# A change to a kernel

A Trainium2 kernel in Tile for eight cores. Each change is traced through the code before it is run; then its result is given, and at the end why.

## The inputs

From the reference program:

~~~python
kernel_name = 'mk_seq_preln_d1_jaxref_r4_40e712'
~~~

The reference program's inputs, by name, type and shape, before any split over the cores:

~~~text
L0_attn_x: bfloat16 [8, 512, 256]
L0_attn_ln1_w: bfloat16 [256]
L0_attn_ln1_b: bfloat16 [256]
L0_attn_q_w: bfloat16 [64, 256]
L0_attn_q_b: bfloat16 [64]
L0_attn_k_w: bfloat16 [64, 256]
L0_attn_k_b: bfloat16 [64]
L0_attn_v_w: bfloat16 [256, 256]
L0_attn_v_b: bfloat16 [256]
L0_attn_o_w: bfloat16 [256, 256]
L0_attn_o_b: bfloat16 [256]
L0_attn_ln2_w: bfloat16 [256]
L0_attn_ln2_b: bfloat16 [256]
L0_attn_f1_w: bfloat16 [1024, 256]
L0_attn_f1_b: bfloat16 [1024]
L0_attn_f2_w: bfloat16 [256, 1024]
L0_attn_f2_b: bfloat16 [256]
L0_ffn_W_fc: bfloat16 [1024, 256]
L0_ffn_ln_w: bfloat16 [1024]
L0_ffn_ln_b: bfloat16 [1024]
L0_ffn_W_proj: bfloat16 [256, 1024]
~~~

## The kernel

This version passes the check below. Lines that stand in the diff are not repeated here, as marked.

~~~python
import concourse.bass as bass
import concourse.tile as tile
from concourse import mybir
from concourse.masks import make_identity
FP = mybir.dt.float32
BF = mybir.dt.bfloat16
ACT = mybir.ActivationFunctionType
ALU = mybir.AluOpType
AX = mybir.AxisListType
PSUM = bass.MemoryType.PSUM
GROUP = [list(range(8))]
EPS = 1e-5
CORES = ("core_a", "core_b", "hbm")
def input_shard_spec():
    return {
        "L0_attn_x": (CORES, None, None),
        "L0_attn_f1_w": (CORES, None),
        "L0_attn_f1_b": (CORES,),
        "L0_attn_f2_w": (None, CORES),
        "L0_ffn_W_fc": (CORES, None),
        "L0_ffn_W_proj": (None, CORES),
        "L0_ffn_ln_w": (CORES,),
        "L0_ffn_ln_b": (CORES,),
    }
def kernel(tc, ins, outs):
    nc = tc.nc
    with (
        tc.tile_pool(name="const", bufs=1) as cp,
        tc.tile_pool(name="work", bufs=2) as wp,
        tc.tile_pool(name="ptr", bufs=2, space=PSUM) as ptr,
        tc.tile_pool(name="pmm", bufs=4, space=PSUM) as pmm,
# ... lines 32 to 97 stand in the diff
    w12f = cp.tile([128, 8, 257], FP, name="w12f")
    m2f = cp.tile([128, 260], FP, name="m2f")
    w34f = cp.tile([128, 8, 260], FP, name="w34f")
# ... lines 101 to 392 stand in the diff
~~~

## The check

Each version is built for the chip and then run in the instruction-level simulator with its race detector on. The run must end, and the outputs must be finite and agree with the reference within bounds. A version can fail by a data race, a semaphore race, a deadlock, NaN or inf, wrong values, a read of memory that it has not written, or a refusal by the build. The simulator fills memory that was never written with NaN and refuses most reads of bytes that still belong to an earlier tile. Tile gives a tile its slot at its first write; tiles of one tag take their slots in the order in which the code first writes them, while other ready work may be reordered; a deadlock over slots is found when the kernel is built.

## Change 1, to the kernel above

~~~diff
--- before.py
+++ after.py
@@ -32,66 +32,88 @@
         tc.tile_pool(name="psm", bufs=2, space=PSUM) as psm,
     ):
         body(tc, nc, ins, outs, cp, wp, ptr, pmm, psm)
+class InOrder:
+    def __init__(self, tc, eng):
+        self.tc, self.eng, self.last = tc, eng, None
+    def pin(self, ins):
+        if self.last is not None:
+            self.tc.add_manual_dep(
+                ins.ins, self.last.ins.name,
+                mybir.DependencyInfo(mybir.DependencyClass.NoSync, mybir.DependencyReason.DATA),
+                reason="keep_in_program_order",
+            )
+        self.last = ins
+        return ins
+    def __getattr__(self, name):
+        f = getattr(self.eng, name)
+        def call(*a, **k):
+            return self.pin(f(*a, **k))
+        return call
 def body(tc, nc, ins, outs, cp, wp, ptr, pmm, psm):
     out = outs[0]
     x = ins["L0_attn_x"]
     g = lambda n: ins["L0_attn_" + n]
-    V, S, G, T = nc.vector, nc.scalar, nc.gpsimd, nc.tensor
+    V, S, G, T, Y = (InOrder(tc, e) for e in (nc.vector, nc.scalar, nc.gpsimd, nc.tensor, nc.sync))
+    plan = []
+    def at(t, fn, *a):
+        plan.append((t, len(plan), fn, a))
     ident = cp.tile([128, 128], BF, name="ident")
-    make_identity(nc, ident[:])
+    G.memset(ident[:], 1.0)
+    G.affine_select(out=ident[:], in_=ident[:], compare_op=ALU.is_equal, fill=0.0, base=0,
+                    pattern=[[1, 128]], channel_multiplier=-1)
     nhalf = cp.tile([128, 4], FP, name="nhalf")
     V.memset(nhalf[:], -0.5)
     ones = cp.tile([128, 128], BF, name="ones")
     V.memset(ones[:], 1.0)
     onesf = cp.tile([128, 128], FP, name="onesf")
     V.memset(onesf[:], 1.0)
-    epsr = cp.tile([1, 1], FP, name="epsr")
-    V.memset(epsr[:], 1e-6)
     vt = cp.tile([128, 4, 257], BF, name="vt")
     V.memset(vt[:, :, 256:257], 1.0)
     xs = cp.tile([128, 4, 256], BF, name="xs")
     xsrc = x[0, :, :].rearrange("(c p) d -> p c d", p=128)
-    nc.sync.dma_start(xs[:, 0, :], xsrc[:, 0, :])
-    nc.sync.dma_start(xs[:, 1, :], xsrc[:, 1, :])
+    ow = cp.tile([128, 2, 256], BF, name="ow")
+    vw = cp.tile([128, 2, 256], BF, name="vw")
     qk = cp.tile([128, 256], BF, name="qk")
-    nc.sync.dma_start(qk[0:64, :], g("q_w")[:, :])
-    nc.sync.dma_start(qk[64:128, :], g("k_w")[:, :])
-    ow = cp.tile([128, 2, 256], BF, name="ow")
-    nc.sync.dma_start(ow[:], g("o_w")[:, :].rearrange("(k p) d -> p k d", p=128))
-    vw = cp.tile([128, 2, 256], BF, name="vw")
-    nc.sync.dma_start(vw[:], g("v_w")[:, :].rearrange("(k p) d -> p k d", p=128))
-    nc.sync.dma_start(xs[:, 2:4, :], xsrc[:, 2:4, :])
+    f1n = cp.tile([128, 256], BF, name="f1n")
+    f2n = cp.tile([128, 2, 128], BF, name="f2n")
     fpn = cp.tile([128, 2, 256], BF, name="fpn")
-    nc.sync.dma_start(fpn[:, 0, :], ins["L0_ffn_W_fc"][:, :])
-    nc.sync.dma_start(fpn[:, 1, :].rearrange("p (k h) -> p k h", k=2),
-                      ins["L0_ffn_W_proj"][:, :].rearrange("(k p) h -> p k h", p=128))
-    f1n = cp.tile([128, 256], BF, name="f1n")
-    nc.sync.dma_start(f1n[:], g("f1_w")[:, :])
-    f2n = cp.tile([128, 2, 128], BF, name="f2n")
-    nc.sync.dma_start(f2n[:], g("f2_w")[:, :].rearrange("(k p) h -> p k h", p=128))
     obr = cp.tile([128, 256], BF, name="obr")
-    nc.sync.dma_start(obr[:], g("o_b")[:].unsqueeze(0).to_broadcast([128, 256]))
-    va = cp.tile([128, 7], BF, name="va")
+    f2br = cp.tile([128, 256], BF, name="f2br")
+    va = cp.tile([128, 5], BF, name="va")
+    vo = cp.tile([128, 2], BF, name="vo")
+    vb = cp.tile([128, 7], BF, name="vb")
     def col(t, i, v, n, eng):
         eng.dma_start(t[:, i:i + n], v[:].rearrange("(k p) -> p k", k=n))
     with nc.allow_non_contiguous_dma(reason="vector columns"):
-        col(va, 0, g("ln1_w"), 2, nc.gpsimd)
-        col(va, 2, g("ln1_b"), 2, nc.gpsimd)
-        col(va, 4, g("v_b"), 2, nc.gpsimd)
-        nc.gpsimd.dma_start(va[0:64, 6:7], g("q_b")[:].unsqueeze(1))
-        nc.gpsimd.dma_start(va[64:128, 6:7], g("k_b")[:].unsqueeze(1))
-        vb = cp.tile([128, 7], BF, name="vb")
-        col(vb, 0, g("ln2_w"), 2, nc.sync)
-        col(vb, 2, g("ln2_b"), 2, nc.sync)
-        col(vb, 4, g("f1_b"), 1, nc.sync)
-        col(vb, 5, ins["L0_ffn_ln_w"], 1, nc.sync)
-        col(vb, 6, ins["L0_ffn_ln_b"], 1, nc.sync)
-    f2br = cp.tile([128, 256], BF, name="f2br")
-    nc.sync.dma_start(f2br[:], g("f2_b")[:].unsqueeze(0).to_broadcast([128, 256]))
+        Y.dma_start(xs[:, 0, :], xsrc[:, 0, :])
+        Y.dma_start(ow[:], g("o_w")[:, :].rearrange("(k p) d -> p k d", p=128))
+        Y.dma_start(qk[0:64, :], g("q_w")[:, :])
+        Y.dma_start(qk[64:128, :], g("k_w")[:, :])
+        Y.dma_start(vw[:], g("v_w")[:, :].rearrange("(k p) d -> p k d", p=128))
+        Y.dma_start(xs[:, 1, :], xsrc[:, 1, :])
+        Y.dma_start(xs[:, 2:4, :], xsrc[:, 2:4, :])
+        col(vo, 0, g("v_b"), 2, Y)
+        Y.dma_start(f1n[:], g("f1_w")[:, :])
+        Y.dma_start(f2n[:], g("f2_w")[:, :].rearrange("(k p) h -> p k h", p=128))
+        Y.dma_start(obr[:], g("o_b")[:].unsqueeze(0).to_broadcast([128, 256]))
+        col(vb, 0, g("ln2_w"), 2, Y)
+        col(vb, 2, g("ln2_b"), 2, Y)
+        col(vb, 4, g("f1_b"), 1, Y)
+        Y.dma_start(fpn[:, 0, :], ins["L0_ffn_W_fc"][:, :])
+        Y.dma_start(fpn[:, 1, :].rearrange("p (k h) -> p k h", k=2),
+                    ins["L0_ffn_W_proj"][:, :].rearrange("(k p) h -> p k h", p=128))
+        Y.dma_start(f2br[:], g("f2_b")[:].unsqueeze(0).to_broadcast([128, 256]))
+        col(vb, 5, ins["L0_ffn_ln_w"], 1, Y)
+        col(vb, 6, ins["L0_ffn_ln_b"], 1, Y)
+        col(va, 0, g("ln1_w"), 2, G)
+        col(va, 2, g("ln1_b"), 2, G)
+        G.dma_start(va[0:64, 4:5], g("q_b")[:].unsqueeze(1))
+        G.dma_start(va[64:128, 4:5], g("k_b")[:].unsqueeze(1))
     mask = cp.tile([128, 128], BF, name="mask")
-    G.memset(mask[:], 1.0)
-    G.affine_select(out=mask[:], in_=mask[:], compare_op=ALU.is_ge, fill=0.0, base=0,
-                    pattern=[[1, 128]], channel_multiplier=-1)
+    identf = cp.tile([128, 128], FP, name="identf")
+    def mk_mask():
+        G.affine_select(out=mask[:], in_=ones[:], compare_op=ALU.is_ge, fill=0.0, base=0,
+                        pattern=[[1, 128]], channel_multiplier=-1)
     gs = cp.tile([128, 2], FP, name="gs")
     gr = cp.tile([128, 8, 2], FP, name="gr")
     m1f = cp.tile([128, 257], FP, name="m1f")
@@ -101,292 +123,351 @@
     m1, w12, m2, w34 = (t[:].bitcast(BF) for t in (m1f, w12f, m2f, w34f))
     o = [cp.tile([128, 256], BF, name=f"o{c}") for c in range(4)]
     every = [cp.tile([128, 8, 256], BF, name=f"every{c}") for c in range(4)]
+    vaf = cp.tile([128, 6], FP, name="vaf")
+    vbf = cp.tile([128, 7], FP, name="vbf")
+    qkT = cp.tile([128, 2, 128], BF, name="qkT")
+    woT = cp.tile([128, 2, 256], BF, name="woT")
+    wvo = cp.tile([128, 2, 256], BF, name="wvo")
+    vbo = cp.tile([1, 256], BF, name="vbo")
+    def four(shape, dt, nm, n=4):
+        return [cp.tile(shape, dt, name=f"{nm}{c}") for c in range(n)]
+    xn = four([128, 256], BF, "xn")
+    y0 = four([128, 256], BF, "y0")
+    xf = four([128, 256], BF, "xf")
+    y1 = four([128, 256], FP, "y1")
+    res = four([128, 256], FP, "res")
+    hn = four([128, 256], BF, "hn")
+    x1 = four([128, 256], FP, "x1")
+    x1l = four([128, 256], FP, "x1l")
+    zn = four([128, 256], BF, "zn")
+    xnT = four([128, 2, 128], BF, "xnT")
+    hnT = four([128, 2, 256], BF, "hnT", 2)
+    znT = four([128, 2, 256], BF, "znT", 2)
+    phq = four([64, 128], BF, "phq")
+    phk = four([64, 128], BF, "phk")
+    g1 = four([128, 8, 256], BF, "g1", 2)
+    g2 = four([128, 8, 256], BF, "g2", 2)
+    g2s = four([128, 8, 256], BF, "g2s", 2)
+    mv0 = four([128, 2], FP, "mv0")
+    mv1 = four([128, 2], FP, "mv1")
+    mv2 = four([128, 2], FP, "mv2")
+    tt = four([128, 4], FP, "tt")
+    rs = four([128, 5], FP, "rs")
+    csr = cp.tile([128, 256], FP, name="csr")
+    lbr = cp.tile([128, 256], FP, name="lbr")
     with tc.collective(replica_groups=GROUP, sems=7,
                        shared_outs=[gr[:], w12f[:], w34f[:]] + [e[:] for e in every]) as cc:
         def bcast(i, dst, src):
             inc = cc.remote_dma_broadcast_einops(dst, src, remote_sem=cc.sems[i], repeat="R p f -> S p R f")
+            G.pin(cc.last_trigger)
             cc.wait_inc(cc.sems[i], inc, acquire=[dst])
-        def stats(src):
+        def power(c, i):
+            G.tensor_tensor(rs[c][:, i:i + 1], tt[c][:, i:i + 1], nhalf[:, 0:1], ALU.pow)
+        def stats(src, mv, c, i, m_=1.0, a_=EPS):
             st = wp.tile([128, 6], FP, name="st", bufs=4)
-            mv = wp.tile([128, 2], FP, name="mv", bufs=6)
             V.bn_stats(st[:], src)
             V.bn_aggr(mv[:], st[:])
-            return mv
-        def rstd(var, aff):
-            n = len(aff)
-            t = wp.tile([128, n], FP, name=f"rin{n}", bufs=4)
-            for i, (m_, a_) in enumerate(aff):
-                V.tensor_scalar(t[:, i:i + 1], var, m_, a_, ALU.mult, ALU.add)
-            r = wp.tile([128, n], FP, name=f"rs{n}", bufs=6)
-            G.tensor_tensor(r[:], t[:], nhalf[:, 0:n], ALU.pow)
-            return r
-        def transp(src, dst, copy):
+            V.tensor_scalar(tt[c][:, i:i + 1], mv[:, 1:2], m_, a_, ALU.mult, ALU.add)
+        def va_cast():
+            V.tensor_copy(vaf[:, 0:5], va[:])
+            V.tensor_scalar(vaf[:, 5:6], va[:, 4:5], 1.0, None, ALU.add)
+        def vb_cast():
+            V.tensor_copy(vbf[:], vb[:])
+        def tr2(src):
             p = ptr.tile([128, 2, 128], BF, name="p", tag="tr")
             for k in range(2):
-                T.transpose(p[:, k, :], src[:, k * 128:(k + 1) * 128], ident[:])
-            copy(dst, p[:])
-        vcopy = V.tensor_copy
-        scopy = S.copy
-        qkT = cp.tile([128, 2, 128], BF, name="qkT")
-        qkTw = cp.tile([128, 2, 128], BF, name="qkTw")
-        woT = cp.tile([128, 2, 256], BF, name="woT")
-        wvo = cp.tile([128, 2, 256], BF, name="wvo")
-        wvow = cp.tile([128, 2, 256], BF, name="wvow")
-        vbo = cp.tile([1, 256], BF, name="vbo")
-        vaf = cp.tile([128, 7], FP, name="vaf")
-        qkb = cp.tile([128, 2], FP, name="qkb")
-        def prep_qk():
-            p = ptr.tile([128, 2, 128], BF, name="p", tag="tr")
-            for k in range(2):
-                T.transpose(p[:, k, :], qk[:, k * 128:(k + 1) * 128], ident[:])
-            scopy(qkT[:], p[:])
-            vcopy(vaf[:], va[:])
-            for k in range(2):
-                V.tensor_scalar(qkTw[:, k, :], qkT[:, k, :], vaf[:, k:k + 1], None, ALU.mult)
-            pb = psm.tile([128, 1], FP, name="pb", tag="sm")
-            for k in range(2):
-                T.matmul(pb[:], qkT[:, k, :], va[:, 2 + k:3 + k], start=k == 0, stop=k == 1)
-            V.tensor_tensor(qkb[:, 0:1], pb[:], vaf[:, 6:7], ALU.add)
-            V.tensor_scalar(qkb[:, 1:2], qkb[:, 0:1], 1.0, None, ALU.add)
-        def prep_vo():
-            for k in range(2):
-                p = ptr.tile([128, 2, 128], BF, name="p", tag="tr")
-                for m in range(2):
-                    T.transpose(p[:, m, :], ow[:, m, k * 128:(k + 1) * 128], ident[:])
-                (scopy if k == 0 else vcopy)(woT[:, k, :].rearrange("p (m f) -> p m f", m=2), p[:])
-            pw = pmm.tile([128, 2, 256], FP, name="pw", tag="mm")
+                T.transpose(p[:, k, :], src(k), ident[:])
+            return p
+        st8 = {}
+        def wo_t(k):
+            st8["wo", k] = tr2(lambda m: ow[:, m, k * 128:(k + 1) * 128])
+        def wo_e(k):
+            (S.copy if k == 0 else V.tensor_copy)(woT[:, k, :].rearrange("p (m f) -> p m f", m=2), st8["wo", k][:])
+        def qk_t():
+            st8["qk"] = tr2(lambda k: qk[:, k * 128:(k + 1) * 128])
+        def qk_e():
+            S.copy(qkT[:], st8["qk"][:])
+        def wvo_m():
             for d in range(2):
+                p = st8["wvo", d] = pmm.tile([128, 256], FP, name="pw", tag="mm")
                 for k in range(2):
-                    T.matmul(pw[:, d, :], vw[:, k, d * 128:(d + 1) * 128], woT[:, k, :], start=k == 0, stop=k == 1)
-            scopy(wvo[:], pw[:])
-            for d in range(2):
-                V.tensor_scalar(wvow[:, d, :], wvo[:, d, :], vaf[:, d:d + 1], None, ALU.mult)
-            pb = psm.tile([1, 256], FP, name="pb", tag="sm")
-            for k in range(2):
-                T.matmul(pb[:], va[:, 4 + k:5 + k], woT[:, k, :], start=k == 0, stop=False)
-            for k in range(2):
-                T.matmul(pb[:], va[:, 2 + k:3 + k], wvo[:, k, :], start=False, stop=k == 1)
-            scopy(vbo[:], pb[:])
-        xn = cp.tile([128, 4, 256], BF, name="xn")
-        y0 = cp.tile([128, 4, 256], BF, name="y0")
-        xf = cp.tile([128, 4, 256], BF, name="xf")
-        y1 = cp.tile([128, 4, 256], FP, name="y1")
-        res = cp.tile([128, 4, 256], FP, name="res")
-        hn = cp.tile([128, 4, 256], BF, name="hn")
-        x1 = cp.tile([128, 4, 256], FP, name="x1")
-        zn = cp.tile([128, 4, 256], BF, name="zn")
-        xnT = [cp.tile([128, 2, 128], BF, name=f"xnT{c}") for c in range(4)]
-        hnT = [cp.tile([128, 2, 256], BF, name=f"hnT{c}") for c in range(2)]
-        znT = [cp.tile([128, 2, 256], BF, name=f"znT{c}") for c in range(2)]
-        phq = [cp.tile([64, 128], BF, name=f"phq{c}") for c in range(4)]
-        phk = [cp.tile([64, 128], BF, name=f"phk{c}") for c in range(4)]
-        g1 = [cp.tile([128, 8, 256], BF, name=f"g1{c}") for c in range(2)]
-        g2 = [cp.tile([128, 8, 256], BF, name=f"g2{c}") for c in range(2)]
-        g2s = [cp.tile([128, 8, 256], BF, name=f"g2s{c}") for c in range(2)]
-        def front_ln(c):
-            mv = stats(xs[:, c, :])
-            r = rstd(mv[:, 1:2], [(1.0, EPS), (1.0 + EPS, EPS * EPS)])
-            V.tensor_scalar(xn[:, c, :], xs[:, c, :], mv[:, 0:1], r[:, 1:2], ALU.subtract, ALU.mult)
-            V.tensor_scalar(y0[:, c, :], xs[:, c, :], mv[:, 0:1], r[:, 0:1], ALU.subtract, ALU.mult)
-        def front_t(c):
-            transp(xn[:, c, :], xnT[c][:], scopy)
-        def front_qk(c):
-            pq = pmm.tile([128, 128], FP, name="pq", tag="mm")
-            for k in range(2):
-                T.matmul(pq[:], qkTw[:, k, :], xnT[c][:, k, :], start=k == 0, stop=k == 1)
-            e = wp.tile([128, 128], BF, name="e")
-            S.activation(e[:], pq[:], ACT.Exp, bias=qkb[:, 0:1])
-            V.tensor_scalar(e[:], e[:], 1.0, None, ALU.min)
-            V.scalar_tensor_tensor(phq[c][:], pq[0:64, :], qkb[0:64, 1:2], e[0:64, :], ALU.add, ALU.max)
-            V.scalar_tensor_tensor(phk[c][:], pq[64:128, :], qkb[64:128, 1:2], e[64:128, :], ALU.add, ALU.max)
-        def front_v(c):
-            pv = pmm.tile([128, 256], FP, name="pv", tag="mm")
-            for k in range(2):
-                T.matmul(pv[:], xnT[c][:, k, :], wvow[:, k, :], start=k == 0, stop=False)
-            T.matmul(pv[:], ones[0:1, 0:128], vbo[:], start=False, stop=True)
-            scopy(vt[:, c, 0:256], pv[:])
-        def adds(c):
-            G.tensor_tensor(y0[:, c, :], y0[:, c, :], obr[:], ALU.add)
-            G.tensor_tensor(xf[:, c, :], xs[:, c, :], f2br[:], ALU.add)
-        def attn(c):
-            ps = pmm.tile([128, 4, 128], FP, name="ps", tag="mm")
-            sc = wp.tile([128, 4, 128], BF, name="sc")
-            for j in range(c + 1):
+                    T.matmul(p[:], vw[:, k, d * 128:(d + 1) * 128], woT[:, k, :], start=k == 0, stop=k == 1)
+        def wvo_e():
+            S.copy(wvo[:, 0, :], st8["wvo", 0][:])
+            V.tensor_copy(wvo[:, 1, :], st8["wvo", 1][:])
+        def vbo_m():
+            pb = st8["vbo"] = psm.tile([1, 256], FP, name="pb", tag="sm")
+            for k in range(2):
+                T.matmul(pb[:], vo[:, k:k + 1], woT[:, k, :], start=k == 0, stop=k == 1)
+        def vbo_e():
+            S.copy(vbo[:], st8["vbo"][:])
+        def ln0(c):
+            stats(xs[:, c, :], mv0[c], c, 0, 1.0 + EPS, EPS * EPS)
+            V.tensor_scalar(tt[c][:, 1:2], mv0[c][:, 1:2], EPS, None, ALU.add)
+        def xn_(c):
+            V.tensor_scalar(xn[c][:], xs[:, c, :], mv0[c][:, 0:1], rs[c][:, 0:1], ALU.subtract, ALU.mult)
+        def y0_(c):
+            V.tensor_scalar(rs[c][:, 4:5], mv0[c][:, 0:1], rs[c][:, 1:2], -1.0, ALU.mult, ALU.mult)
+            S.activation(y0[c][:], xs[:, c, :], ACT.Identity, bias=rs[c][:, 4:5], scale=rs[c][:, 1:2])
+        def y0_add(c):
+            G.tensor_tensor(y0[c][:], y0[c][:], obr[:], ALU.add)
+        def xf_add(c):
+            G.tensor_tensor(xf[c][:], xs[:, c, :], f2br[:], ALU.add)
+        def xn_t(c):
+            st8["xn", c] = tr2(lambda k: xn[c][:, k * 128:(k + 1) * 128])
+        def xn_e(c):
+            p = st8["xn", c]
+            V.tensor_scalar(xnT[c][:, 0, :], p[:, 0, :], vaf[:, 0:1], vaf[:, 2:3], ALU.mult, ALU.add)
+            S.activation(xnT[c][:, 1, :], p[:, 1, :], ACT.Identity, bias=vaf[:, 3:4], scale=vaf[:, 1:2])
+        def qk_m(c):
+            pq = st8["pq", c] = pmm.tile([128, 128], FP, name="pq", tag="mm")
+            for k in range(2):
+                T.matmul(pq[:], qkT[:, k, :], xnT[c][:, k, :], start=k == 0, stop=k == 1)
+        def exp_(c):
+            pq = st8["pq", c]
+            e = st8["e", c] = wp.tile([128, 128], BF, name="e")
+            S.activation(e[:], pq[:], ACT.Exp, bias=vaf[:, 4:5])
+            z = st8["z", c] = wp.tile([128, 128], BF, name="z")
+            S.activation(z[:], pq[:], ACT.Identity, bias=vaf[:, 5:6])
+        def phi_(c):
+            e, z = st8["e", c], st8["z", c]
+            V.scalar_tensor_tensor(phq[c][:], e[0:64, :], 1.0, z[0:64, :], ALU.min, ALU.max)
+            V.scalar_tensor_tensor(phk[c][:], e[64:128, :], 1.0, z[64:128, :], ALU.min, ALU.max)
+        def v_m(c):
+            p = st8["pv", c] = pmm.tile([128, 256], FP, name="pv", tag="mm")
+            for k in range(2):
+                T.matmul(p[:], xnT[c][:, k, :], wvo[:, k, :], start=k == 0, stop=False)
+            T.matmul(p[:], ones[0:1, 0:128], vbo[:], start=False, stop=True)
+        def v_e(c):
+            S.copy(vt[:, c, 0:256], st8["pv", c][:])
+        def sc_m(c):
+            ps = st8["ps", c] = pmm.tile([128, 4, 128], FP, name="ps", tag="mm")
+            for j in range(c, -1, -1):
                 T.matmul(ps[:, j, :], phk[j][:], phq[c][:], start=True, stop=True)
+        def sc_e(c):
+            ps = st8["ps", c]
+            sc = st8["sc", c] = wp.tile([128, 4, 128], BF, name="sc")
             V.tensor_tensor(sc[:, c, :], ps[:, c, :], mask[:], ALU.mult)
             if c:
-                scopy(sc[:, 0:c, :], ps[:, 0:c, :])
-            pa = pmm.tile([128, 257], FP, name="pa", tag="mm")
+                S.copy(sc[:, 0:c, :], ps[:, 0:c, :])
+        def av_m(c):
+            sc = st8["sc", c]
+            pa = st8["pa", c] = pmm.tile([128, 257], FP, name="pa", tag="mm")
             for j in range(c + 1):
                 T.matmul(pa[:], sc[:, j, :], vt[:, j, :], start=j == 0, stop=j == c)
-            den = wp.tile([128, 1], FP, name="den")
-            V.tensor_scalar(den[:], pa[:, 256:257], 1e-6, None, ALU.add)
-            rd = wp.tile([128, 1], FP, name="rd")
-            V.reciprocal(rd[:], den[:])
-            V.scalar_tensor_tensor(y1[:, c, :], pa[:, 0:256], rd[:], y0[:, c, :], ALU.mult, ALU.add)
+        def y1_(c):
+            pa = st8["pa", c]
+            d = wp.tile([128, 2], FP, name="den")
+            V.tensor_scalar(d[:, 0:1], pa[:, 256:257], 1e-6, None, ALU.add)
+            V.reciprocal(d[:, 1:2], d[:, 0:1])
+            V.scalar_tensor_tensor(y1[c][:], pa[:, 0:256], d[:, 1:2], y0[c][:], ALU.mult, ALU.add)
         def ln2(c):
-            mv = stats(y1[:, c, :])
-            r = rstd(mv[:, 1:2], [(1.0, EPS)])
-            G.tensor_tensor(res[:, c, :], xf[:, c, :], y1[:, c, :], ALU.add)
-            V.tensor_scalar(hn[:, c, :], y1[:, c, :], mv[:, 0:1], r[:, 0:1], ALU.subtract, ALU.mult)
-            transp(hn[:, c, :], hnT[c // 2][:, :, (c % 2) * 128:(c % 2 + 1) * 128], scopy)
-        vbf = cp.tile([128, 7], FP, name="vbf")
-        def gamma_send():
-            V.tensor_reduce(gs[:], fpn[:], axis=AX.X, op=ALU.add, apply_absolute_value=True)
-            bcast(0, gr[:], gs[:])
-        def prep_f12():
-            vcopy(vbf[:], vb[:])
-            p = ptr.tile([128, 2, 128], BF, name="p", tag="tr")
-            for k in range(2):
-                T.transpose(p[:, k, :], f1n[:, k * 128:(k + 1) * 128], ident[:])
-            f1u = wp.tile([128, 2, 128], BF, name="f1u")
-            scopy(f1u[:], p[:])
-            for k in range(2):
-                V.tensor_scalar(m1[:, k * 128:(k + 1) * 128], f1u[:, k, :], vbf[:, k:k + 1], None, ALU.mult)
+            stats(y1[c][:], mv1[c], c, 2)
+        def res_(c):
+            G.tensor_tensor(res[c][:], xf[c][:], y1[c][:], ALU.add)
+        def hn_(c):
+            V.tensor_scalar(hn[c][:], y1[c][:], mv1[c][:, 0:1], rs[c][:, 2:3], ALU.subtract, ALU.mult)
+        def hn_t(c):
+            st8["hn", c] = tr2(lambda k: hn[c][:, k * 128:(k + 1) * 128])
+        def hn_e(c):
+            S.copy(hnT[c // 2][:, :, (c % 2) * 128:(c % 2 + 1) * 128], st8["hn", c][:])
+        def f1_t():
+            st8["f1"] = tr2(lambda k: f1n[:, k * 128:(k + 1) * 128])
+        def f1_e():
+            u = st8["f1u"] = wp.tile([128, 2, 128], BF, name="f1u")
+            S.copy(u[:], st8["f1"][:])
+        def f1_s():
+            for k in range(2):
+                V.tensor_scalar(m1[:, k * 128:(k + 1) * 128], st8["f1u"][:, k, :], vbf[:, k:k + 1], None, ALU.mult)
+        def f1_b():
             pb = psm.tile([128, 1], FP, name="pb", tag="sm")
             for k in range(2):
-                T.matmul(pb[:], f1u[:, k, :], vb[:, 2 + k:3 + k], start=k == 0, stop=k == 1)
+                T.matmul(pb[:], st8["f1u"][:, k, :], vb[:, 2 + k:3 + k], start=k == 0, stop=k == 1)
             V.tensor_tensor(m1f[:, 256:257], pb[:], vbf[:, 4:5], ALU.add)
-            p = ptr.tile([128, 2, 128], BF, name="p", tag="tr")
-            for m in range(2):
-                T.transpose(p[:, m, :], f2n[:, m, :], ident[:])
-            scopy(m1[:, 256:512].rearrange("p (m f) -> p m f", m=2), p[:])
-            bcast(1, w12f[:], m1f[:])
-        def prep_q():
-            gt = wp.tile([128, 2], FP, name="gt")
+        def f2_t():
+            st8["f2"] = tr2(lambda m: f2n[:, m, :])
+        def f2_e():
+            S.copy(m1[:, 256:512].rearrange("p (m f) -> p m f", m=2), st8["f2"][:])
+        def gamma_sum():
+            for i in range(2):
+                j = wp.tile([128, 256], BF, name="junk")
+                S.activation(j[:], fpn[:, i, :], ACT.Abs, accum_out=gs[:, i:i + 1])
+        def q_g():
+            gt = st8["gt"] = wp.tile([128, 2], FP, name="gt")
             V.tensor_reduce(gt[:], gr[:].rearrange("p r a -> p a r"), axis=AX.X, op=ALU.add)
-            pg = psm.tile([128, 2], FP, name="pg", tag="sm")
+            pg = st8["pg"] = psm.tile([128, 2], FP, name="pg", tag="sm")
             T.matmul(pg[:], onesf[:], gt[:], start=True, stop=True)
+        def q_q():
+            pg = st8["pg"]
             th = wp.tile([128, 2, 2], FP, name="th")
             n = 0.5 / (1024 * 256)
             V.tensor_scalar(th[:, 0, :], pg[:], n, 0.5e-6, ALU.mult, ALU.add)
             V.tensor_scalar(th[:, 1, :], pg[:], -n, -0.5e-6, ALU.mult, ALU.add)
             a = wp.tile([128, 2, 256], BF, name="a")
-            q = wp.tile([128, 2, 256], BF, name="q")
+            q = st8["q"] = wp.tile([128, 2, 256], BF, name="q")
             for i in range(2):
                 V.tensor_scalar(a[:, i, :], fpn[:, i, :], th[:, 1, i:i + 1], None, ALU.is_lt)
                 V.scalar_tensor_tensor(q[:, i, :], fpn[:, i, :], th[:, 0, i:i + 1], a[:, i, :], ALU.is_gt, ALU.subtract)
-            p = ptr.tile([128, 2, 128], BF, name="p", tag="tr")
-            for k in range(2):
-                T.transpose(p[:, k, :], q[:, 0, k * 128:(k + 1) * 128], ident[:])
-            scopy(m2[:, 0:256].rearrange("p (m f) -> p m f", m=2), p[:])
-            p = ptr.tile([128, 2, 128], BF, name="p", tag="tr")
-            for m in range(2):
-                T.transpose(p[:, m, :], q[:, 1, m * 128:(m + 1) * 128], ident[:])
-            pu = wp.tile([128, 2, 128], BF, name="pu")
-            scopy(pu[:], p[:])
+        def q_t():
+            q = st8["q"]
+            st8["q0"] = tr2(lambda k: q[:, 0, k * 128:(k + 1) * 128])
+            st8["q1"] = tr2(lambda k: q[:, 1, k * 128:(k + 1) * 128])
+        def q_e():
+            S.copy(m2[:, 0:256].rearrange("p (m f) -> p m f", m=2), st8["q0"][:])
+            pu = st8["pu"] = wp.tile([128, 2, 128], BF, name="pu")
+            V.tensor_copy(pu[:], st8["q1"][:])
             V.tensor_scalar(m2[:, 256:512].rearrange("p (m f) -> p m f", m=2), pu[:], vbf[:, 5:6], None, ALU.mult)
+        def q_c():
             pc = psm.tile([128, 2, 2], FP, name="pc", tag="sm")
             for m in range(2):
-                T.matmul(pc[:, m, :], pu[:, m, :], vb[:, 5:7], start=True, stop=True)
-            vcopy(m2f[:, 256:260], pc[:].rearrange("p a b -> p (a b)"))
-            bcast(2, w34f[:], m2f[:])
-        csr = cp.tile([128, 256], FP, name="csr")
-        lbr = cp.tile([128, 256], FP, name="lbr")
-        identf = cp.tile([128, 128], FP, name="identf")
-        vcopy(identf[:], ident[:])
-        def rows():
+                T.matmul(pc[:, m, :], st8["pu"][:, m, :], vb[:, 5:7], start=True, stop=True)
+            V.tensor_copy(m2f[:, 256:260], pc[:].rearrange("p a b -> p (a b)"))
+        def rows_m():
+            V.tensor_copy(identf[:], ident[:])
             ct = wp.tile([128, 4], FP, name="ct")
             V.tensor_reduce(ct[:], w34f[:, :, 256:260].rearrange("p r a -> p a r"), axis=AX.X, op=ALU.add)
-            pr = psm.tile([128, 2, 2, 128], FP, name="pr", tag="sm")
+            pr = st8["pr"] = psm.tile([128, 2, 2, 128], FP, name="pr", tag="sm")
             for t in range(2):
                 for m in range(2):
                     T.matmul(pr[:, t, m, :], ct[:, 2 * m + t:2 * m + t + 1].to_broadcast([128, 128]), identf[:],
                              start=True, stop=True)
-            vcopy(csr[:], pr[:, 0, :, :].rearrange("p a b -> p (a b)"))
-            vcopy(lbr[:], pr[:, 1, :, :].rearrange("p a b -> p (a b)"))
-        def ffn1_up(h):
-            for b in range(8):
-                p = pmm.tile([128, 256], FP, name="pf", tag="mm")
-                for k in range(2):
-                    T.matmul(p[:], w12[:, b, k * 128:(k + 1) * 128], hnT[h][:, k, :], start=k == 0, stop=k == 1)
-                S.activation(g1[h][:, b, :], p[:], ACT.Gelu, bias=w12f[:, b, 256:257])
-        def ffn1_down(c):
+        def rows_e():
+            S.copy(csr[:], st8["pr"][:, 0, :, :].rearrange("p a b -> p (a b)"))
+            S.copy(lbr[:], st8["pr"][:, 1, :, :].rearrange("p a b -> p (a b)"))
+        def f1_up(h, b):
+            p = pmm.tile([128, 256], FP, name="pf", tag="mm")
+            for k in range(2):
+                T.matmul(p[:], w12[:, b, k * 128:(k + 1) * 128], hnT[h][:, k, :], start=k == 0, stop=k == 1)
+            S.activation(g1[h][:, b, :], p[:], ACT.Gelu, bias=w12f[:, b, 256:257])
+        def f1_down(c):
             h, cs = c // 2, slice((c % 2) * 128, (c % 2 + 1) * 128)
-            p = pmm.tile([128, 256], FP, name="pf2", tag="mm")
+            p = st8["pd", c] = pmm.tile([128, 256], FP, name="pf2", tag="mm")
             for b in range(8):
                 T.matmul(p[:], g1[h][:, b, cs], w12[:, b, 256:512], start=b == 0, stop=b == 7)
-            V.tensor_tensor(x1[:, c, :], p[:], res[:, c, :], ALU.add)
-            mv = stats(x1[:, c, :])
-            r = rstd(mv[:, 1:2], [(1.0, EPS)])
-            V.tensor_scalar(zn[:, c, :], x1[:, c, :], mv[:, 0:1], r[:, 0:1], ALU.subtract, ALU.mult)
-            transp(zn[:, c, :], znT[h][:, :, cs], vcopy)
-        def addlb(c):
-            G.tensor_tensor(x1[:, c, :], x1[:, c, :], lbr[:], ALU.add)
-        def ffn2_up(h):
-            for b in range(0, 8, 2):
-                p = pmm.tile([128, 2, 256], FP, name="pg", tag="mm")
-                for bb in range(2):
-                    for k in range(2):
-                        T.matmul(p[:, bb, :], w34[:, b + bb, k * 128:(k + 1) * 128], znT[h][:, k, :], start=k == 0, stop=k == 1)
-                S.activation(g2[h][:, b:b + 2, :], p[:], ACT.Gelu)
-                V.tensor_tensor(g2s[h][:, b:b + 2, :], g2[h][:, b:b + 2, :], g2[h][:, b:b + 2, :], ALU.mult)
-        def ffn2_down(c):
+        def x1_(c):
+            V.tensor_tensor(x1[c][:], st8["pd", c][:], res[c][:], ALU.add)
+            stats(x1[c][:], mv2[c], c, 3)
+        def zn_(c):
+            V.tensor_scalar(zn[c][:], x1[c][:], mv2[c][:, 0:1], rs[c][:, 3:4], ALU.subtract, ALU.mult)
+        def zn_t(c):
+            st8["zn", c] = tr2(lambda k: zn[c][:, k * 128:(k + 1) * 128])
+        def zn_e(c):
+            V.tensor_copy(znT[c // 2][:, :, (c % 2) * 128:(c % 2 + 1) * 128], st8["zn", c][:])
+        def lb_add(c):
+            G.tensor_tensor(x1l[c][:], x1[c][:], lbr[:], ALU.add)
+        def f2_up(h, b):
+            p = pmm.tile([128, 2, 256], FP, name="pg", tag="mm")
+            for bb in range(2):
+                for k in range(2):
+                    T.matmul(p[:, bb, :], w34[:, b + bb, k * 128:(k + 1) * 128], znT[h][:, k, :], start=k == 0, stop=k == 1)
+            S.activation(g2[h][:, b:b + 2, :], p[:], ACT.Gelu)
+        def sq(h, b):
+            V.tensor_tensor(g2s[h][:, b:b + 2, :], g2[h][:, b:b + 2, :], g2[h][:, b:b + 2, :], ALU.mult)
+        def f2_down(c):
             h, cs = c // 2, slice((c % 2) * 128, (c % 2 + 1) * 128)
-            psq = psm.tile([128, 2], FP, name="psq", tag="sm")
+            psq = st8["psq", c] = psm.tile([128, 2], FP, name="psq", tag="sm")
             for b in range(8):
                 T.matmul(psq[:, 0:1], g2[h][:, b, cs], ones[:, 0:1], start=b == 0, stop=b == 7)
             for b in range(8):
                 T.matmul(psq[:, 1:2], g2s[h][:, b, cs], ones[:, 0:1], start=b == 0, stop=b == 7)
-            p = pmm.tile([128, 256], FP, name="pp", tag="mm")
+            p = st8["pp", c] = pmm.tile([128, 256], FP, name="pp", tag="mm")
             for b in range(8):
                 T.matmul(p[:], g2[h][:, b, cs], w34[:, b, 256:512], start=b == 0, stop=b == 7)
-            mu = wp.tile([128, 1], FP, name="mu")
-            V.tensor_scalar(mu[:], psq[:, 0:1], -1.0 / 1024, None, ALU.mult)
-            q2 = wp.tile([128, 3], FP, name="q2")
-            V.tensor_tensor(q2[:, 0:1], mu[:], mu[:], ALU.mult)
+        def var_(c):
+            psq = st8["psq", c]
+            q2 = st8["q2", c] = wp.tile([128, 4], FP, name="q2")
+            V.tensor_scalar(q2[:, 3:4], psq[:, 0:1], -1.0 / 1024, None, ALU.mult)
+            V.tensor_tensor(q2[:, 0:1], q2[:, 3:4], q2[:, 3:4], ALU.mult)
             V.scalar_tensor_tensor(q2[:, 1:2], psq[:, 1:2], 1.0 / 1024, q2[:, 0:1], ALU.mult, ALU.subtract)
             V.tensor_scalar(q2[:, 2:3], q2[:, 1:2], 0.0, EPS, ALU.max, ALU.add)
-            rr = wp.tile([128, 1], FP, name="rr")
+            rr = st8["rr", c] = wp.tile([128, 1], FP, name="rr")
             G.tensor_tensor(rr[:], q2[:, 2:3], nhalf[:, 0:1], ALU.pow)
+        def o_(c):
             t = wp.tile([128, 256], FP, name="t")
-            V.scalar_tensor_tensor(t[:], csr[:], mu[:], p[:], ALU.mult, ALU.add)
-            V.scalar_tensor_tensor(o[c][:], t[:], rr[:], x1[:, c, :], ALU.mult, ALU.add)
+            V.scalar_tensor_tensor(t[:], csr[:], st8["q2", c][:, 3:4], st8["pp", c][:], ALU.mult, ALU.add)
+            V.scalar_tensor_tensor(o[c][:], t[:], st8["rr", c][:], x1l[c][:], ALU.mult, ALU.add)
+        def send(c):
             bcast(3 + c, every[c][:], o[c][:])
-            nc.sync.dma_start(out[:, c * 128:(c + 1) * 128, :].rearrange("r p d -> p r d"), every[c][:])
-        front_ln(0)
-        prep_qk()
-        front_ln(1)
-        front_t(0)
-        front_qk(0)
-        prep_vo()
-        front_t(1)
-        front_qk(1)
-        front_v(0)
-        adds(0)
-        attn(0)
-        front_ln(2)
-        front_v(1)
-        gamma_send()
-        adds(1)
-        attn(1)
-        front_ln(3)
-        front_t(2)
-        front_qk(2)
-        ln2(0)
-        prep_f12()
-        front_v(2)
-        adds(2)
-        front_t(3)
-        front_qk(3)
-        ln2(1)
-        attn(2)
-        front_v(3)
-        adds(3)
-        prep_q()
-        ln2(2)
-        attn(3)
-        ln2(3)
-        ffn1_up(0)
-        ffn1_up(1)
-        ffn1_down(0)
-        ffn1_down(1)
-        rows()
-        ffn1_down(2)
-        ffn1_down(3)
+            Y.dma_start(out[:, c * 128:(c + 1) * 128, :].rearrange("r p d -> p r d"), every[c][:])
+        at(2.7, wo_t, 0)
+        at(2.75, wo_t, 1)
+        at(3.0, wo_e, 0)
+        at(3.0, wo_e, 1)
+        at(3.3, wvo_m)
+        at(3.0, va_cast)
+        at(3.55, qk_t)
+        at(3.8, qk_e)
+        at(4.0, vbo_m)
+        at(4.25, wvo_e)
+        at(4.3, vbo_e)
+        at(2.9, mk_mask)
+        LAG = 1.2
         for c in range(4):
-            addlb(c)
-        ffn2_up(0)
-        ffn2_up(1)
+            u = LAG * c
+            at(2.2 + u, ln0, c)
+            at(2.8 + u, power, c, 0)
+            at(3.4 + u, power, c, 1)
+            at(3.4 + u, xn_, c)
+            at(3.8 + u, xn_t, c)
+            at(4.2 + u, xn_e, c)
+            at(4.6 + u, qk_m, c)
+            at(4.8 + u, v_m, c)
+            at(4.95 + u, exp_, c)
+            at(5.3 + u, v_e, c)
+            at(5.35 + u, phi_, c)
+            at(5.4 + u, y0_, c)
+            at(5.7 + u, y0_add, c)
+            at(5.75 + u, sc_m, c)
+            at(6.0 + u, sc_e, c)
+            at(6.4 + u, av_m, c)
+            at(6.8 + u, y1_, c)
+            at(7.4 + u, ln2, c)
+            at(7.5 + u, xf_add, c)
+            at(8.0 + u, power, c, 2)
+            at(8.1 + u, res_, c)
+            at(8.6 + u, hn_, c)
+            at(9.0 + u, hn_t, c)
+            at(9.3 + u, hn_e, c)
+        at(5.6, f1_t)
+        at(5.65, f2_t)
+        at(5.9, f1_e)
+        at(6.1, f2_e)
+        at(6.2, vb_cast)
+        at(6.3, f1_s)
+        at(6.4, f1_b)
+        at(6.7, bcast, 1, w12f[:], m1f[:])
+        at(6.9, gamma_sum)
+        at(7.8, bcast, 0, gr[:], gs[:])
+        at(12.0, q_g)
+        at(12.4, q_q)
+        at(13.6, q_t)
+        at(13.9, q_e)
+        at(14.3, q_c)
+        at(14.8, bcast, 2, w34f[:], m2f[:])
+        for b in range(8):
+            at(11.0 + 0.35 * b, f1_up, 0, b)
+            at(14.0 + 0.35 * b, f1_up, 1, b)
         for c in range(4):
-            ffn2_down(c)
+            u = (c % 2) * 1.1 + (c // 2) * 2.6
+            at(16.8 + u, f1_down, c)
+            at(17.9 + u, x1_, c)
+            at(18.7 + u, power, c, 3)
+            at(19.3 + u, zn_, c)
+            at(19.8 + u, zn_t, c)
+            at(20.1 + u, zn_e, c)
+        at(19.85, rows_m)
+        at(20.2, rows_e)
+        for c in range(4):
+            at(21.0 + c, lb_add, c)
+        for h in range(2):
+            for b in range(0, 8, 2):
+                at(21.5 + 0.3 * b + 2.6 * h, f2_up, h, b)
+                at(22.0 + 0.3 * b + 2.6 * h, sq, h, b)
+        for c in range(4):
+            u = 1.5 * c
+            at(27.0 + u, f2_down, c)
+            at(28.0 + u, var_, c)
+            at(28.2 + u, o_, c)
+            at(29.0 + u, send, c)
+        for _, _, fn, a in sorted(plan, key=lambda e: e[:2]):
+            fn(*a)
~~~

### Trace

1. Inventory of the diff, in order.
- Hunk 1a: class `InOrder` wraps each engine, and `pin` adds a NoSync edge from every instruction to the previous one on that wrapper. `V,S,G,T,Y` become wrappers.
- Hunk 1b: `make_identity` becomes memset plus `affine_select`. `epsr` goes. The loads are reordered on `Y` and `G`, `va` shrinks to 5 columns, `vo` holds v_b, and `mask` is built from `ones`.
- Hunk 2a: per-chunk tiles replace `[128,4,256]` ones (`xn`, `y0`, `xf`, `y1`, `res`, `hn`, `x1`, `zn`), and `x1l`, `tt`, `rs`, `mv0..2` are per-chunk tiles too.
- Hunk 2b: `bcast` pins `cc.last_trigger`. The LN1 affine moves into `xn_e`, so `qkTw`, `wvow` and `qkb` go. `gamma_sum` uses ACT Abs with `accum_out`.
- Hunk 2c: work is emitted from a sorted `plan`. PSUM tags stay `tr` (2), `mm` (4) and `sm` (2), and sems[1] is now used before sems[0].

2. Does the pinning make a cycle? `add_manual_dep(ins.ins, self.last.ins.name, ...)` makes the newer instruction depend on the older one, so every edge points backward in emission order. Data dependencies also point backward. A cycle therefore needs a slot wait pointing forward: a tile whose first write is emitted before the last reader of its slot's earlier owner. Each tag has to be run.

3. Tag `tr`, 2 slots, as (write, read):
- wo0 (2.7, 3.0), wo1 (2.75, 3.0), qk (3.55, 3.8), xn0 (3.8, 4.2), xn1 (5.0, 5.4).
- f1 (5.6, 5.9), f2 (5.65, 6.1), xn2 (6.2, 6.6), xn3 (7.4, 7.8).
- hn0..3 write at 9.0, 10.2, 11.4, 12.6 and read 0.3 later.
- q0 and q1 (13.6, 13.9), then zn0..3 at 19.8, 20.9, 22.4, 23.5, each read 0.3 later.

The tight place is xn2 after f1 and f2, and both are read by 6.1. Never are three live; no forward wait arises.

4. Tag `mm`, 4 slots:
- wvo takes two at 3.3, read at 4.25. pq0 is 4.6 to 4.95, pv0 4.8 to 5.3, ps0 5.75 to 6.0.
- pq1 is 5.8 to 6.15, pv1 6.0 to 6.5, pa0 6.4 to 6.8, ps1 6.95 to 7.2. At most three are live.
- The last front trip is ps3 9.35 to 9.6 and pa3 10.0 to 10.4. `f1_up` and `f2_up` read their tile in the same call.
- pd0 is 16.8 to 17.9, pd1 17.9 to 19.0, pd2 19.4 to 20.5, pd3 20.5 to 21.6. At 17.9, `f1_down(1)` and `x1_(0)` meet, but two live tiles fit.
- pp0 is 27.0 to 28.2, and pp3 ends at 32.7.

5. Tag `sm`, 2 slots: vbo 4.0 to 4.3, pb at 6.4 inside one call, pg 12.0 to 12.4, pc at 14.3, pr 19.85 to 20.2, psq0 27 to 28, psq1 28.5 to 29.5. `pr` is 2·2·128·4 = 2048 bytes, one bank. The pools total 2+4+2 = 8 banks, so PSUM holds.

6. Work tags with two buffers: `e` and `z` live 4.95+u to 5.35+u with u stepping 1.2, `sc` 6.0+u to 6.4+u, `q2` and `rr` 28+u to 28.2+u with step 1.5. `f1u`, `gt`, `q` and `pu` are allocated once; `junk` is allocated twice with no later reader. Every reader is emitted before the third allocation.

7. Is any value read before its writer is emitted?
- `va_cast` 3.0 precedes `xn_e(0)` 4.2, `qk_e` 3.8 precedes `qk_m(0)` 4.6, and `wvo_e` 4.25 and `vbo_e` 4.3 precede `v_m(0)` 4.8.
- `power(c,0)` 2.8+u follows `ln0` 2.2+u and precedes `xn_` 3.4+u; `power(c,1)` precedes `y0_` 5.4+u.
- `mk_mask` 2.9 precedes `sc_e(0)` 6.0. `vb_cast` 6.2 precedes `f1_s` 6.3. For c=2, 3.8+2.4 stays after `f2_e` at 6.1.
- `hn_e(1)` 10.5 precedes `f1_up(0,0)` 11.0; `hn_e(3)` 12.9 precedes `f1_up(1,0)` 14.0.
- `zn_e(1)` 21.2 precedes `f2_up(0,0)` 21.5; `zn_e(3)` 23.8 precedes `f2_up(1,0)` 24.1.
- `rows_e` 20.2 precedes `lb_add(0)` 21.0. The last `sq` is at 26.4, before 27.0.

All `st8` keys therefore exist, and no tile is read unwritten.

8. Payloads of the broadcasts. `m1f` has 257 fp32 columns: `f1_s` fills bf16 0:256, `f2_e` fills 256:512, and `f1_b` fills fp32 column 256, all before 6.7. `m2f` gets bf16 0:512 from `q_e` and fp32 256:260 from `q_c`, before 14.8. `gs` gets both columns at 6.9, sent at 7.8. No hole goes out.

9. Could the new order of sends hang the cores? sems[1] then sems[0] then sems[2] is the same on all eight, each semaphore is used once, and `wait_inc` uses that call's own `inc`. V blocks at `q_g` (12.0) on `gr`; every core's send at 7.8 depends only on earlier work. PE blocks at `f1_up` (11.0) on a send at 6.7 likewise. The `every` destinations are written once. How `cc.last_trigger` is built is not printed; its use fits an instruction handle with `.ins`.

10. Could the NoSync edge remove a needed semaphore? `V.bn_stats(st[:], src)` is followed at once by `V.bn_aggr(mv[:], st[:])`, and the Trainium skill's VectorE page says a same-engine read-after-write is not made safe by the drain. The edge is an extra one naming the same pair of instructions, with Tile's own tracking of RAW beside it. Nothing printed has it replace the tracked dependency; this remains the least certain mechanism.

11. PSUM sharing. `xn_e` has V read `p[:, 0, :]` and S read `p[:, 1, :]`, one bank, which the skill's PSUM page makes a collision if simultaneous, reads against reads included. Both are accesses to one tile, so Tile's bank tracking serialises them. `sc_e` is the same shape. In `f2_down`, column 0's chain ends before column 1's `start`, so clearing the bits of the bank costs nothing.

12. Arithmetic.
- `xn` uses rs column 0, from (1+EPS, EPS²); `y0` uses column 1, from var+EPS, with bias −mean·r. Both equal the former formulas.
- `xnT = xn·w + b` replaces the folded weights, so `vbo` now needs only v_b·Wo, which `vbo_m` gives.
- phi was max(min(e,1), pq+b+1). Now `z` carries the +1 through `vaf[:, 5:6]`. It is equal up to bf16 rounding of z.
- `mask` with `is_ge` keeps j≥p as before. `ident` keeps 1 where j−p is 0.
- Abs with `accum_out` sums |W| in fp32 into `gs`.

13. Operand rules. `phi_` for k reads `e[64:128]` and `z[64:128]`, both starting in the same quadrant, so the two-input hazard is absent. GpSimd ops (`power`, the adds) touch only SBUF. bf16 reads of PSUM are element-aligned. DMA on `G` and `Y` does not cast.

14. Space. New tiles (`x1l` 4 KiB, `z`, `junk`, small columns) add a few KiB while `xnT`, `g1` and others keep their sizes. The large tiles are `every` 16 KiB, `g1/g2/g2s` 24 KiB, the fp32 chunk tiles 16 KiB and w12/w34 about 16 KiB, far below 208 KiB.

15. Weighing. The slot order, the first-read order and the formulas all close. The riskiest new access is `f1_up` and the other PE work held in fixed order behind a remote receive; it is closed by `at(6.7, bcast, 1, ...)` preceding it on every core. Residual doubt sits in `G.pin(cc.last_trigger)` and in how the manual edge combines with tracked ones. The forecast is a pass.

Verdict before the run: it passes the check (chance of passing: 77 in 100).

### Result

The version passed the check.

## Why change 1 passed

A near version read memory that it had not written, or went out of bounds:

~~~text
concourse.bass_interp.WorkerFailure: Worker process crashed during simulation: 1 (exit code 1), 2 (exit code 1), 4 (exit code 1), 5 (exit code 1)
Worker 1 raised RuntimeError: Attempt to read data for sbuf tensor znT1_220 (id: 88) accessed memory that's partially uninitialized
(The other workers' errors are in this exception's `raised`, and on stderr.)
~~~

From that version to this one:

~~~diff
--- before.py
+++ after.py
@@ -462,10 +462,10 @@
         for h in range(2):
             for b in range(0, 8, 2):
-                at(21.5 + 0.3 * b + 2.2 * h, f2_up, h, b)
-                at(22.0 + 0.3 * b + 2.2 * h, sq, h, b)
+                at(21.5 + 0.3 * b + 2.6 * h, f2_up, h, b)
+                at(22.0 + 0.3 * b + 2.6 * h, sq, h, b)
         for c in range(4):
             u = 1.5 * c
-            at(26.5 + u, f2_down, c)
-            at(27.7 + u, var_, c)
+            at(27.0 + u, f2_down, c)
+            at(28.0 + u, var_, c)
             at(28.2 + u, o_, c)
             at(29.0 + u, send, c)
~~~

`f2_up(h, b)` reads all 256 columns of `znT[h][:, k, :]`, while each `zn_e(c)` fills only 128 of them, `(c % 2) * 128` onward. The emission times alone decide whether the read comes after the write in program order. By the code, `sorted(plan, key=lambda e: e[:2])` fixes that order, and a read emitted before its writer has no earlier write to depend on.

For `znT1`, chunk 3 has u = 1.1 + 2.6 = 3.7, so `zn_e(3)` stands at 20.1 + 3.7 = 23.8. The line `at(21.5 + 0.3 * b + 2.6 * h, f2_up, h, b)` puts `f2_up(1, 0)` at 24.1, which is 0.3 later.

The near version had `2.2 * h`, so that call stood at 23.7, 0.1 before `zn_e(3)`. By then only `zn_e(2)`, at 22.7, had written, columns 0:128 of each `znT[1][:, k, :]`. That is the message's "sbuf tensor znT1_220" with "partially uninitialized" memory. It names the tensor but no instruction; the reader is likely the first matmul of `f2_up(1, 0)`.

Half 0 holds in both versions: `zn_e(1)` at 21.2 precedes 21.5. The last `sq` now stands at 26.4, before `f2_down(0)` at 27.0.

On a chip. No chip run of this version is shown, and a pass in the simulator leaves that open.

The trace in hindsight. The forecast was right. Step 7 decided it, with "`zn_e(3)` 23.8 precedes `f2_up(1,0)` 24.1", the very order that the near version broke. Step 15 nevertheless named `f1_up` behind a remote receive as the riskiest access, whereas the near run points to `f2_up` on `znT`, with only 0.3 to spare. The pass settles for the simulator the two open doubts: `G.pin(cc.last_trigger)`, whose construction is not printed, and whether the manual NoSync edges displace tracked dependencies. Those two points rested on unseen code.

To carry over. When a kernel's calls are emitted from a table of hand-set times, compute the time of the last writer of each piece of a tile and of the first reader of the whole tile, for every half, because a read emitted too early gets no dependency on the writer.
